# A change to a kernel

A Trainium2 kernel in Tile for eight cores. Each change is traced through the code before it is run; then its result is given, and at the end why.

## The inputs

From the reference program:

~~~python
kernel_name = 'mk_xattn_ffn_d1_seqx_r4_246e97'
~~~

The reference program's inputs, by name, type and shape, before any split over the cores:

~~~text
x: bfloat16 [2, 1024, 256]
ctx_1024: bfloat16 [2, 77, 256]
L0_xattn_Wq: bfloat16 [256, 256]
L0_xattn_bq: bfloat16 [256]
L0_xattn_Wk: bfloat16 [256, 256]
L0_xattn_bk: bfloat16 [256]
L0_ffn_Wr: bfloat16 [256, 8]
L0_ffn_W1: bfloat16 [8, 256, 1024]
L0_ffn_b1: bfloat16 [8, 1024]
L0_ffn_W2: bfloat16 [8, 1024, 256]
L0_ffn_b2: bfloat16 [8, 256]
~~~

## The kernel

This version passes the check below.

~~~python
from concourse import mybir
import concourse.bass as bass
BF = mybir.dt.bfloat16
F32 = mybir.dt.float32
I16 = mybir.dt.int16
I32 = mybir.dt.int32
ALU = mybir.AluOpType
ACTF = mybir.ActivationFunctionType
AX = mybir.AxisListType
NC8 = ("core_a", "core_b", "hbm")
L = 77
C = 96
E = 8
def input_shard_spec():
    return {"x": (None, NC8, None)}
def kernel(tc, ins, outs):
    nc = tc.nc
    x, ctx = ins["x"], ins["ctx_1024"]
    Wq, bq, Wk, bk = (ins["L0_xattn_" + n] for n in ("Wq", "bq", "Wk", "bk"))
    Wr, W1, b1, W2, b2 = (ins["L0_ffn_" + n] for n in ("Wr", "W1", "b1", "W2", "b2"))
    out = outs[0]
    V, S, G, T = nc.vector, nc.scalar, nc.gpsimd, nc.tensor
    groups = [list(range(8))]
    with (
        tc.sbuf_pool(name="sb", bufs=1) as sb,
        tc.psum_pool(name="psy", bufs=1) as psy,
        tc.psum_pool(name="ps", bufs=6) as ps,
    ):
        cnt = [0]
        def sbt(shape, dt, name):
            return sb.tile(shape, dt, name=name)
        def pst(shape, dt=F32):
            cnt[0] += 1
            return ps.tile(shape, dt, tag="ps", name=f"ps{cnt[0]}")
        def scopy(o, i):
            S.activation(o, i, ACTF.Copy)
        ms = tc.manual_schedule()
        ms.__enter__()
        xt = sbt([128, 2, 256], BF, "xt")
        ct = sbt([L, 2, 256], BF, "ct")
        wq = sbt([128, 2, 256], BF, "wq")
        wk = sbt([128, 2, 256], BF, "wk")
        wr = sbt([128, 2, 8], BF, "wr")
        rqk = sbt([4, 128], BF, "rqk")
        rb1 = sbt([64, 128], BF, "rb1")
        b2r = sbt([8, 256], BF, "b2r")
        w1 = [sbt([128, 2, 1024], BF, f"w1_{e}") for e in range(E)]
        w2 = [sbt([128, 8, 256], BF, f"w2_{e}") for e in range(E)]
        nc.sync.dma_start(out=xt[:], in_=x.rearrange("b t d -> t b d"))
        nc.scalar.dma_start(out=wk[:], in_=Wk.rearrange("(k p) d -> p k d", p=128))
        nc.sync.dma_start(out=wq[:], in_=Wq.rearrange("(k p) d -> p k d", p=128))
        nc.scalar.dma_start(out=ct[:], in_=ctx.rearrange("b t d -> t b d"))
        nc.sync.dma_start(out=rqk[0:2, :], in_=bq.rearrange("(k p) -> k p", p=128))
        nc.scalar.dma_start(out=rqk[2:4, :], in_=bk.rearrange("(k p) -> k p", p=128))
        for e in range(E):
            nc.sync.dma_start(out=w1[e][:], in_=W1[e].rearrange("(k p) f -> p k f", p=128))
            nc.sync.dma_start(out=w2[e][:], in_=W2[e].rearrange("(k p) d -> p k d", p=128))
            if e == 1:
                nc.sync.dma_start(out=b2r[:], in_=b2[:, :])
        ident = sbt([128, 128], BF, "ident")
        ones = sbt([128, 128], BF, "ones")
        zeros = sbt([128, 128], BF, "zeros")
        pw = sbt([128, 2], F32, "pw")
        mean_w = sbt([128, 128], BF, "mean_w")
        eights = sbt([128, 128], BF, "eights")
        w8f = sbt([128, 8], F32, "w8f")
        w8r = sbt([1, 8], BF, "w8r")
        upper8 = sbt([128, 128], BF, "upper8")
        slot = sbt([128, E, C], I16, "slot")
        wrc = sbt([128, 2, 8], F32, "wrc")
        wrh = sbt([128, 2, 2, 9], BF, "wrh")
        V.memset(ones[:], 1.0)
        V.memset(zeros[:], 0.0)
        V.memset(pw[:], -0.5)
        V.memset(mean_w[:], 1.0 / 256)
        V.memset(eights[:], 8.0)
        V.memset(wrh[:, 0, :, 8:9], -1.0 / 256)
        V.memset(wrh[:, 1, :, 8:9], 0.0)
        G.affine_select(out=ident[:], in_=ones[:], compare_op=ALU.is_equal, fill=0.0,
                        base=0, pattern=[[-1, 128]], channel_multiplier=1)
        nc.gpsimd.dma_start(out=wr[:], in_=Wr.rearrange("(k p) e -> p k e", p=128))
        nc.gpsimd.dma_start(out=rb1[:], in_=b1.rearrange("e (k p) -> (e k) p", p=128))
        G.iota(w8f[:], pattern=[[-1, 8]], base=8, channel_multiplier=0,
               allow_small_or_imprecise_dtypes=True)
        G.tensor_copy(w8r[:], w8f[0:1, :])
        G.affine_select(out=upper8[:], in_=eights[:], compare_op=ALU.is_gt, fill=0.0,
                        base=0, pattern=[[1, 128]], channel_multiplier=-1)
        def warm(n):
            pw_ = pst([128, 64])
            for _ in range(n):
                T.matmul(pw_[:], ones[:], ones[:, 0:64], start=True, stop=True)
        fin = sbt([128, 2, 256], BF, "fin")
        fall = sbt([128, 8, 2, 256], BF, "fall")
        st = sbt([128, 2, 6], F32, "st")
        mv = sbt([128, 2, 2], F32, "mv")
        ve = sbt([128, 2], F32, "ve")
        r1 = sbt([128, 2], F32, "r1")
        xn = sbt([128, 2, 256], BF, "xn")
        xT = sbt([128, 2, 2, 128], BF, "xT")
        A = sbt([128, 2, 256], BF, "A")
        ctxT = sbt([128, 2, 2, L], BF, "ctxT")
        bqk = sbt([128, 4], BF, "bqk")
        b1c = sbt([128, 64], BF, "b1c")
        uv = sbt([128, 4], F32, "uv")
        vb = sbt([128, 2, 128], BF, "vb")
        M = sbt([128, 2, 2, L], BF, "M")
        xnT = sbt([128, 2, 2, 128], BF, "xnT")
        warm(36)
        for b in range(2):
            V.bn_stats(st[:, b], xt[:, b])
        for b in range(2):
            V.bn_aggr(mv[:, b], st[:, b])
        V.tensor_scalar(ve[:], mv[:, :, 1], 1e-5, None, ALU.add)
        G.tensor_tensor(r1[:], ve[:], pw[:], ALU.pow)
        px = pst([128, 2, 2, 128], BF)
        for b in range(2):
            for k in range(2):
                T.transpose(px[:, b, k, :], xt[:, b, k * 128:(k + 1) * 128], ident[:])
        scopy(xT[:], px[:])
        warm(10)
        pas = [None, None]
        for m in (1, 0):
            pas[m] = pst([128, 256])
            for k in range(2):
                T.matmul(pas[m][:], wk[:, k, m * 128:(m + 1) * 128], wq[:, k, :], start=(k == 0), stop=(k == 1))
        V.tensor_scalar(A[:, 1, :], pas[1][:], 1.0 / 32, None, ALU.mult)
        S.activation(A[:, 0, :], pas[0][:], ACTF.Copy, scale=1.0 / 32)
        pr = pst([128, 4], BF)
        T.transpose(pr[:], rqk[:], ident[:4, :4])
        pc = pst([128, 2, 2, L + 1], BF)
        for k in range(2):
            for b in range(2):
                T.transpose(pc[:, k, b, 0:L], ct[:, b, k * 128:(k + 1) * 128], ident[:L, :L])
        scopy(ctxT[:], pc[:, :, :, 0:L])
        pwr = pst([128, 8])
        for k in range(2):
            T.matmul(pwr[:], mean_w[:], wr[:, k, :], start=(k == 0), stop=(k == 1))
        V.tensor_copy(bqk[:], pr[:])
        puv = pst([128, 4])
        for m in range(2):
            for k in range(2):
                T.matmul(puv[:, m:m + 1], wk[:, k, m * 128:(m + 1) * 128], bqk[:, k:k + 1], start=(k == 0), stop=(k == 1))
        for m in range(2):
            for k in range(2):
                T.matmul(puv[:, 2 + m:3 + m], wq[:, k, m * 128:(m + 1) * 128], bqk[:, 2 + k:3 + k], start=(k == 0), stop=(k == 1))
        G.tensor_scalar(xn[:, 1], xt[:, 1], mv[:, 1, 0:1], r1[:, 1:2], ALU.subtract, ALU.mult)
        V.tensor_scalar(xn[:, 0], xt[:, 0], mv[:, 0, 0:1], r1[:, 0:1], ALU.subtract, ALU.mult)
        V.tensor_scalar(uv[:], puv[:], 1.0 / 32, None, ALU.mult)
        V.tensor_tensor(wrc[:], wr[:], pwr[:].unsqueeze(1).to_broadcast([128, 2, 8]), ALU.subtract)
        V.tensor_copy(wrh[:, 0, :, 0:8], wrc[:])
        V.tensor_tensor(wrh[:, 1, :, 0:8], wrc[:], wrh[:, 0, :, 0:8], ALU.subtract)
        G.tensor_copy(vb[:], uv[:, 0:2].unsqueeze(2).to_broadcast([128, 2, 128]))
        warm(4)
        pxn = pst([128, 2, 2, 128], BF)
        for k in range(2):
            T.transpose(pxn[:, 0, k, :], xn[:, 0, k * 128:(k + 1) * 128], ident[:])
        pm = pst([128, 2, 2, L])
        for m in range(2):
            for k in range(2):
                T.matmul(pm[:, m, :, :], A[:, k, m * 128:(m + 1) * 128], ctxT[:, k, :, :], start=(k == 0), stop=(k == 1))
        for k in range(2):
            T.transpose(pxn[:, 1, k, :], xn[:, 1, k * 128:(k + 1) * 128], ident[:])
        S.activation(M[:, 0], pm[:, 0], ACTF.Identity, bias=uv[:, 2:3])
        S.activation(M[:, 1], pm[:, 1], ACTF.Identity, bias=uv[:, 3:4])
        V.tensor_copy(xnT[:], pxn[:])
        G.iota(slot[:], pattern=[[-1, E], [8, C]], base=8, channel_multiplier=0)
        g = sbt([L, 2, 2, 9], BF, "g")
        pg = pst([L, 2, 9])
        for b in range(2):
            for i in range(4):
                k, h_ = i // 2, i % 2
                T.matmul(pg[:, b, :], ctxT[:, k, b, :], wrh[:, h_, k, :], start=(i == 0), stop=(i == 3))
        warm(6)
        psc = pst([128, 2, L])
        for b in range(2):
            for k in range(2):
                T.matmul(psc[:, b], xnT[:, b, k, :], M[:, k, b, :], start=(k == 0), stop=False)
            for k in range(2):
                T.matmul(psc[:, b], vb[:, k, :], ctxT[:, k, b, :], start=False, stop=(k == 1))
        nmx = sbt([128, 2], F32, "nmx")
        Pe = sbt([128, 2, L], F32, "Pe")
        P = sbt([128, 2, L], BF, "P")
        sm = sbt([128, 2], F32, "sm")
        rs = sbt([128, 2], F32, "rs")
        PT = sbt([L, 2, 128], BF, "PT")
        V.tensor_copy(g[:, 0], pg[:])
        V.tensor_reduce(nmx[:], psc[:], AX.X, ALU.max, negate=True)
        V.tensor_tensor(g[:, 1], pg[:], g[:, 0], ALU.subtract)
        for b in range(2):
            S.activation(Pe[:, b], psc[:, b], ACTF.Exp, bias=nmx[:, b:b + 1], accum_out=sm[:, b:b + 1])
        pys = [psy.tile([128, 256], F32, name=f"py{b}") for b in range(2)]
        for b in range(2):
            T.matmul(pys[b][:], ident[:], xt[:, b], start=True, stop=False, skip_group_check=True)
        plg = pst([128, 2, 9])
        T.matmul(plg[:], zeros[:], ones[:, 0:18], start=True, stop=False, skip_group_check=True)
        for b in range(2):
            for i in range(4):
                k, h_ = i // 2, i % 2
                T.matmul(plg[:, b], xT[:, b, k, :], wrh[:, h_, k, :], start=False, stop=False, skip_group_check=True)
        warm(18)
        V.reciprocal(rs[:], sm[:])
        V.tensor_tensor(P[:], Pe[:], rs[:].unsqueeze(2).to_broadcast([128, 2, L]), ALU.mult)
        ppt = pst([L, 2, 128], BF)
        for b in range(2):
            T.transpose(ppt[:, b], P[:, b], ident[:])
        V.tensor_copy(PT[:], ppt[:])
        warm(6)
        for b in range(2):
            for h_ in range(2):
                T.matmul(plg[:, b], PT[:, b], g[:, h_, b, :], start=False, stop=(h_ == 1), skip_group_check=True)
        for b in range(2):
            T.matmul(pys[b][:], PT[:, b], ct[:, b, :], start=False, stop=False, skip_group_check=True)
        warm(20)
        lm = sbt([128, 2], F32, "lm")
        ew = sbt([128, 2, 8], F32, "ew")
        code = sbt([128, 2], F32, "code")
        oh = sbt([128, 2, 8], BF, "oh")
        ohr = sbt([128, 2, 8], F32, "ohr")
        pos = sbt([128, 2], F32, "pos")
        nmu = sbt([128, 2], F32, "nmu")
        mu = sbt([128, 2], F32, "mu")
        nmr = sbt([128, 1], F32, "nmr")
        lg = sbt([128, 2, 8], F32, "lg")
        sq = sbt([128, 256], F32, "sq")
        ssq = sbt([128, 2], F32, "ssq")
        ve2 = sbt([128, 2], F32, "ve2")
        r2 = sbt([128, 2], F32, "r2")
        h = sbt([128, 2, 256], BF, "h")
        nb2 = sbt([128, 2], F32, "nb2")
        el = sbt([128, 2, 8], F32, "el")
        pe = sbt([128, 2], F32, "pe")
        pmx = sbt([128, 2], F32, "pmx")
        ohg = sbt([128, 2, 8], BF, "ohg")
        Sm = sbt([128, 2, E, C], BF, "Sm")
        Sg = sbt([128, 2, E, C], BF, "Sg")
        V.tensor_copy(nmu[:], plg[:, :, 8])
        V.tensor_reduce(lm[:], plg[:, :, 0:8], AX.X, ALU.max)
        for b in range(2):
            S.activation(sq[:], pys[b][:], ACTF.Square, bias=nmu[:, b:b + 1], accum_out=ssq[:, b:b + 1])
        for b in range(2):
            V.scalar_tensor_tensor(ew[:, b], plg[:, b, 0:8], lm[:, b:b + 1], w8f[:], ALU.is_equal, ALU.mult)
        V.tensor_reduce(code[:], ew[:], AX.X, ALU.max)
        V.tensor_tensor(oh[:], w8f[:].unsqueeze(1).to_broadcast([128, 2, 8]),
                        code[:].unsqueeze(2).to_broadcast([128, 2, 8]), ALU.is_equal)
        V.tensor_scalar(mu[:], nmu[:], -1.0, None, ALU.mult)
        V.tensor_copy(lg[:], plg[:, :, 0:8])
        V.tensor_scalar(ve2[:], ssq[:], 1.0 / 256, 1e-5, ALU.mult, ALU.add)
        G.tensor_tensor(r2[:], ve2[:], pw[:], ALU.pow)
        prk = pst([128, 2, 8])
        T.matmul(prk[:], zeros[:], ones[:, 0:16], start=True, stop=False, skip_group_check=True)
        for b in range(2):
            T.matmul(prk[:, b], ones[0:1, :], w8r[:], start=False, stop=False, skip_group_check=True)
        T.matmul(prk[:, 1], eights[:], oh[:, 0], start=False, stop=False, skip_group_check=True)
        for b in range(2):
            T.matmul(prk[:, b], upper8[:], oh[:, b], start=False, stop=True, skip_group_check=True)
        warm(16)
        prb = pst([128, 64], BF)
        T.transpose(prb[:], rb1[:], ident[:64, :64])
        warm(24)
        for b in range(2):
            V.tensor_tensor_reduce(ohr[:, b], oh[:, b], prk[:, b], 1.0, 0.0, ALU.mult, ALU.add, pos[:, b:b + 1])
        for b in range(2):
            V.tensor_scalar(Sm[:, b], slot[:], pos[:, b:b + 1], None, ALU.is_equal)
        V.tensor_tensor(nmr[:], nmu[:, 1:2], r2[:, 1:2], ALU.mult)
        S.activation(h[:, 1], pys[1][:], ACTF.Identity, bias=nmr[:], scale=r2[:, 1:2])
        V.tensor_scalar(h[:, 0], pys[0][:], mu[:, 0:1], r2[:, 0:1], ALU.subtract, ALU.mult)
        V.scalar_tensor_tensor(nb2[:], lm[:], -1.0, r2[:], ALU.mult, ALU.mult)
        for b in range(2):
            S.activation(el[:, b], lg[:, b], ACTF.Exp, bias=nb2[:, b:b + 1], scale=r2[:, b:b + 1],
                         accum_out=pe[:, b:b + 1])
        V.tensor_copy(b1c[:], prb[:])
        hs = sbt([128, 2, E, C], BF, "hs")
        pds = {}
        for hf in range(2):
            for k in range(2):
                pd = pst([128, 4, C])
                pds[hf, k] = pd
                for b in range(2):
                    T.matmul(pd[:], h[:, b, k * 128:(k + 1) * 128], Sm[:, b, hf * 4:hf * 4 + 4, :],
                             start=(b == 0), stop=(b == 1))
        for k in range(2):
            V.tensor_copy(hs[:, k, 0:4, :], pds[0, k][:])
        STs = sbt([C, E, 2, 128], BF, "STs")
        ohT = sbt([8, 2, 128], BF, "ohT")
        def build_st(e0):
            pt_ = pst([C, 4, 2, 128], BF)
            for i in range(4):
                for b in range(2):
                    T.transpose(pt_[:, i, b, :], Sg[:, b, e0 + i, :], ident[:])
            scopy(STs[:, e0:e0 + 4], pt_[:])
        def b2_term():
            po_ = pst([8, 2, 128], BF)
            for b in range(2):
                T.transpose(po_[:, b, :], ohg[:, b], ident[:])
            scopy(ohT[:], po_[:])
            for b in range(2):
                T.matmul(pys[b][:], ohT[:, b, :], b2r[:], start=False, stop=False, skip_group_check=True)
        gls = {}
        osb = {}
        def mm1(e):
            gl = sb.tile([128, 8, C], BF, tag="gl", bufs=3, name=f"gl{e}")
            gls[e] = gl
            for hf in range(2):
                p1 = pst([128, 4, C])
                for j in range(4):
                    ft = hf * 4 + j
                    for k in range(2):
                        T.matmul(p1[:, j], w1[e][:, k, ft * 128:(ft + 1) * 128], hs[:, k, e, :],
                                 start=(k == 0), stop=(k == 1))
                z = sb.tile([128, 4, C], BF, tag="z", bufs=4, name=f"z{e}{hf}")
                V.tensor_tensor(z[:], p1[:], b1c[:, e * 8 + hf * 4:e * 8 + hf * 4 + 4].unsqueeze(2).to_broadcast([128, 4, C]), ALU.add)
                S.activation(gl[:, hf * 4:hf * 4 + 4], z[:], ACTF.Gelu)
        def mm2(e):
            p2 = pst([C, 256])
            for ft in range(8):
                T.matmul(p2[:], gls[e][:, ft], w2[e][:, ft, :], start=(ft == 0), stop=(ft == 7))
            o = sb.tile([C, 256], BF, tag="o", bufs=4, name=f"o{e}")
            osb[e] = o
            scopy(o[:], p2[:])
        def comb(e):
            for b in range(2):
                T.matmul(pys[b][:], STs[:, e, b, :], osb[e][:], start=False, stop=(e == E - 1),
                         skip_group_check=True)
        mm1(0)
        V.reciprocal(pmx[:], pe[:])
        for k in range(2):
            V.tensor_copy(hs[:, k, 4:8, :], pds[1, k][:])
        mm1(1)
        for b in range(2):
            V.tensor_scalar(ohg[:, b], oh[:, b], pmx[:, b:b + 1], None, ALU.mult)
            V.tensor_scalar(Sg[:, b], slot[:], pos[:, b:b + 1], pmx[:, b:b + 1], ALU.is_equal, ALU.mult)
        mm2(0)
        mm1(2)
        mm2(1)
        build_st(0)
        mm1(3)
        mm2(2)
        comb(0)
        comb(1)
        build_st(4)
        b2_term()
        for e in range(3, E):
            if e + 1 < E:
                mm1(e + 1)
            mm2(e)
            comb(e - 1)
        comb(E - 1)
        V.tensor_copy(fin[:, 0], pys[0][:])
        scopy(fin[:, 1], pys[1][:])
        ms.__exit__(None, None, None)
        with tc.collective(replica_groups=groups, shared_outs=[fall[:]], sems=1) as cc:
            (s2,) = cc.sems
            inc = cc.remote_dma_broadcast_einops(
                fall[:].rearrange("p r b d -> p r (b d)"), fin[:].rearrange("p b d -> p (b d)"),
                remote_sem=s2, repeat="R p f -> S p R f")
            cc.wait_inc(s2, inc, acquire=[fall[:]])
        for b in range(2):
            eng = nc.sync if b == 0 else nc.scalar
            eng.dma_start(out=out[b].rearrange("(r t) d -> t r d", t=128), in_=fall[:, :, b, :])
~~~

## The check

Each version is built for the chip and then run in the instruction-level simulator with its race detector on. The run must end, and the outputs must be finite and agree with the reference within bounds. A version can fail by a data race, a semaphore race, a deadlock, NaN or inf, wrong values, a read of memory that it has not written, or a refusal by the build. The simulator fills memory that was never written with NaN and refuses most reads of bytes that still belong to an earlier tile. Tile gives a tile its slot at its first write; tiles of one tag take their slots in the order in which the code first writes them, while other ready work may be reordered; a deadlock over slots is found when the kernel is built.

## Change 1, to the kernel above

~~~diff
--- before.py
+++ after.py
@@ -1,5 +1,6 @@
 from concourse import mybir
-import concourse.bass as bass
+from concourse.libnrt import PhysicalAddress, logical_to_physical_core_id
+from concourse.replica_groups import get_dma_mask_from_physical
 BF = mybir.dt.bfloat16
 F32 = mybir.dt.float32
 I16 = mybir.dt.int16
@@ -57,6 +58,7 @@
             nc.sync.dma_start(out=w2[e][:], in_=W2[e].rearrange("(k p) d -> p k d", p=128))
             if e == 1:
                 nc.sync.dma_start(out=b2r[:], in_=b2[:, :])
+        pid = nc.sync.partition_id()
         ident = sbt([128, 128], BF, "ident")
         ones = sbt([128, 128], BF, "ones")
         zeros = sbt([128, 128], BF, "zeros")
@@ -349,11 +351,21 @@
         scopy(fin[:, 1], pys[1][:])
         ms.__exit__(None, None, None)
         with tc.collective(replica_groups=groups, shared_outs=[fall[:]], sems=1) as cc:
-            (s2,) = cc.sems
-            inc = cc.remote_dma_broadcast_einops(
-                fall[:].rearrange("p r b d -> p r (b d)"), fin[:].rearrange("p b d -> p (b d)"),
-                remote_sem=s2, repeat="R p f -> S p R f")
-            cc.wait_inc(s2, inc, acquire=[fall[:]])
-        for b in range(2):
-            eng = nc.sync if b == 0 else nc.scalar
-            eng.dma_start(out=out[b].rearrange("(r t) d -> t r d", t=128), in_=fall[:, :, b, :])
+            (s0,) = cc.sems
+            for arm in tc.SwitchCoreId([mybir.EngineType.Pool], n=128):
+                rank = arm.logical % 8
+                root = PhysicalAddress.from_phys(
+                    logical_to_physical_core_id(arm.logical - rank, arm.node_id_4), node_id=arm.pa.node_id)
+                mask = get_dma_mask_from_physical(arm.pa.phys, root.phys)
+                cc.remote_dma(
+                    fall[:, rank].rearrange("p b d -> p (b d)"), fin[:].rearrange("p b d -> p (b d)"),
+                    remote_sem=s0, pid=root.pnc, routing_id=root.rid, dma_engine_mask=mask)
+                if rank == 0:
+                    total = sum(
+                        get_dma_mask_from_physical(
+                            logical_to_physical_core_id(arm.logical + r, arm.node_id_4), root.phys).bit_count()
+                        for r in range(8))
+                    cc.wait_inc(s0, total, acquire=[fall[:]])
+        with tc.If(pid == 0):
+            for b in range(2):
+                nc.sync.dma_start(out=out[b].rearrange("(r t) d -> t r d", t=128), in_=fall[:, :, b, :])
~~~

### Trace

1. Hunks in order.
 - Imports: `import concourse.bass as bass` goes; `PhysicalAddress`, `logical_to_physical_core_id` and `get_dma_mask_from_physical` arrive.
 - After the weight loads: `pid = nc.sync.partition_id()`, a value on the sync queue, inside the manual schedule.
 - Tail: the broadcast of `fin` into every core's `fall` is replaced by one `cc.remote_dma` per core into `fall[:, rank]` of a root; the wait on the one collective semaphore moves into the arm `rank == 0`.
 - Stores: the two `out` DMAs move under `tc.If(pid == 0)`, both on `nc.sync`.
 No PSUM bank, pool tag or tile shape changes.

2. Removed import. Is `bass.` used anywhere? The printed kernel uses `mybir`, `tc`, `nc` and the enums only; no line contains `bass.`. The name is unused, so its removal is harmless.

3. `pid`. It is produced on sync after the weight DMAs and read on sync at the `If`. Both stores in the block are sync DMAs, so the second one moving from `nc.scalar` keeps the block to one issuing engine. `pid == 0` must mean the same core as `rank == 0`. Ranks come from `arm.logical % 8`; with eight cores in `groups = [list(range(8))]`, partition id 0 is member 0, and logical 0 gives rank 0. If the group started at another logical number that is a multiple of 8, the rank would still be 0 for its first core. The two conditions name the same core.

4. Rank arithmetic. Logical 0: rank 0, root logical 0. Logical 3: rank 3, root 3 - 3 = 0. Logical 7: rank 7, root 0. Logical 8, an arm not taken here: rank 0, root 8. `n=128` covers all arms, and only one runs per core. The root address carries `node_id=arm.pa.node_id`, and eight logical cores lie on one chip by the hierarchy, so all have the same node.

5. Shapes. `fall` is `[128, 8, 2, 256]`; `fall[:, rank]` is `[128, 2, 256]`, rearranged to `[128, 512]`. `fin` is `[128, 2, 256]`, rearranged to `[128, 512]`. Both are BF, 1024 bytes per partition. Rank 0 lands in bytes 0 to 1023, rank 3 in 3072 to 4095, rank 7 in 7168 to 8191 of each partition. The eight destinations are disjoint and cover `fall` completely; no element is named twice. The layout in `out` is `(r t)` with r taken from `fall[:, :, b, :]`, so slice r holds tokens r*128 onwards, which is the shard core r held in `xt` if sharding follows rank order, the order the previous einops slot `R` also used.

6. Semaphore count. Each sender uses the engines in `mask = get_dma_mask_from_physical(arm.pa.phys, root.phys)`. The root adds the bit counts of the same function for logical + 0 up to logical + 7 towards `root.phys`. On the root `root.phys` is its own address, and on sender 5 `arm.pa.phys` should equal the physical id of logical 5. The arguments pair up term by term. Could the increment per DMA be 16, as for a local DMA? The Trainium skill states that a participating engine's last descriptor is a strongly ordered +1 write, after that engine's data. For a remote DMA confined to a mask, one +1 per set bit is the matching count. The local top-up by the issuing sequencer or the SWDGE rule of all sixteen engines is described for ordinary DMAs; how `cc.remote_dma` treats it is not printed. The explicit `dma_engine_mask` and the `bit_count()` sum are consistent with each other, and nothing printed contradicts them.

7. Can the wait pass early? One semaphore takes eight senders, but the threshold is the sum of all increments, so it passes only after every engine of every sender has landed. The partial-count hazard of two in-flight DMAs on one semaphore needs a wait below the full sum. There is one wait, at the full sum, with no second wave. No other increment meets it.

8. Is root's `fall` ready when peers write? It is allocated with `bufs=1` under its own name and has no earlier writer or reader in the kernel. `shared_outs=[fall[:]]` still declares it to the collective, which covers the ready handshake. `fin` is written by `V.tensor_copy(fin[:, 0], pys[0][:])` and `scopy(fin[:, 1], pys[1][:])`, and read as the operand of each arm's DMA, which Tile tracks.

9. Non-root cores: do they wait for something that never comes? Ranks 1 to 7 issue a send and skip `wait_inc`. Their own `s0` receives nothing and nobody waits for it. The root receives from all eight, itself included. No cycle forms. `fin` is not rewritten after the send, so no overwrite threatens a send in flight.

10. Order between the Pool wait and the sync store on the root. `cc.wait_inc(s0, total, acquire=[fall[:]])` stands in an arm of `SwitchCoreId` on Pool; the store of `fall` follows outside. `acquire` registers the wait as the access that makes `fall` valid, and the stores read `fall`, so Tile puts a dependency from the block to the sync DMA. Instructions inside a control block are scheduled as one unit, so the dependency attaches to the block. That closes the data race question.

11. Unwritten reads. On ranks 1 to 7 `fall` is never written. Does a core there read it? Both stores stand under `tc.If(pid == 0)`, so the read does not execute. The guard is essential and present.

12. `out` on ranks 1 to 7. Nothing writes it there now. In the passing version all eight cores wrote all of `out` with no ordering between cores; had it been one shared tensor, those writes would be unordered accesses to the same DRAM. So `out` is most likely one copy per core. Whether the check compares every copy or the first core's copy is not printed. If every copy is compared, the seven others hold unwritten memory, NaN by the simulator's fill. The diff restructures the whole tail around a root, and the kernel declares only an input shard spec, leaving `out` whole.

13. DMA legality. Source and destination are SBUF with dim 0 as partitions and a contiguous last run of 512 elements. Each `out` store keeps its earlier shape, 128 partitions by 8 by 256, on sync. The Trainium skill warns of remote writes beside crossbar transposes; all transposes here are TensorE ones, so that warning does not apply.

14. Weighing. Slices, counts, ready handshake and guard agree. The riskiest new access is the root's store of `fall`, closed by `cc.wait_inc(s0, total, acquire=[fall[:]])` at the full sum. The largest open point is step 12: unwritten copies of `out` on seven cores, which would surface as NaN if they were compared. Next comes the builder's handling of the wait inside a single arm. The forecast is a pass, held with moderate confidence.

Verdict before the run: it passes the check (chance of passing: 60 in 100).

### Result

The version passed the check.

## Why change 1 passed

A near version read memory that it had not written, or went out of bounds:

~~~text
concourse.bass_interp.WorkerFailure: Worker process crashed during simulation: 2 (exit code 1), 8 (exit code 1)
Worker 2 raised RuntimeError: Attempt to read data for sbuf tensor fall_178 (id: 43) accessed memory that's uninitialized
(The other workers' errors are in this exception's `raised`, and on stderr.)
~~~

From that version to this one:

~~~diff
--- before.py
+++ after.py
@@ -59,4 +59,5 @@
             if e == 1:
                 nc.sync.dma_start(out=b2r[:], in_=b2[:, :])
+        pid = nc.sync.partition_id()
         ident = sbt([128, 128], BF, "ident")
         ones = sbt([128, 128], BF, "ones")
@@ -366,5 +367,5 @@
                         for r in range(8))
                     cc.wait_inc(s0, total, acquire=[fall[:]])
-        for b in range(2):
-            eng = nc.sync if b == 0 else nc.scalar
-            eng.dma_start(out=out[b].rearrange("(r t) d -> t r d", t=128), in_=fall[:, :, b, :])
+        with tc.If(pid == 0):
+            for b in range(2):
+                nc.sync.dma_start(out=out[b].rearrange("(r t) d -> t r d", t=128), in_=fall[:, :, b, :])
~~~

The change turns a broadcast into a gather, so only the root's `fall` is filled: all eight `cc.remote_dma` calls target `root`, and ranks 1 to 7 receive nothing. The place most easily broken is the store that reads `fall[:, :, b, :]`. In the near version it stood unguarded, and the message reads "Worker 2 raised RuntimeError: Attempt to read data for sbuf tensor fall_178 (id: 43) accessed memory that's uninitialized". The lines that differ add `pid = nc.sync.partition_id()`, put both stores under `with tc.If(pid == 0):` and move the second store to `nc.sync`; the guard is what removes the read on the other cores. The rule, that a DMA's read of never-written SBUF memory fails, comes from the check's text and the message.

On the root, `cc.wait_inc(s0, total, acquire=[fall[:]])` protects the read. It executes nothing itself: it declares the count, and later accesses to `fall` wait for it. It stands in one arm only; a dependent after the join waits for the largest count over the arms, and the join pads the others up to it. The root therefore stores after `total`, and ranks 1 to 7, whose `s0` gets no remote increment, do not hang. `total` sums the mask bits of all eight senders, matching the masks passed as `dma_engine_mask`.

The trace in hindsight. Step 11 decided it: on ranks 1 to 7 "`fall` is never written", and the guard keeps the read from executing. The near version's message confirms that.

Step 10 is false in "the Pool wait": without `block_collective=True`, `wait_inc` puts no wait on Pool; later accesses to `fall` carry it. Its "the dependency attaches to the block" is false too: the stores wait for the announced count, not for the end of the block. Its conclusion that the data race is closed stands. Step 9 is false in "nobody waits for it": every announced count is waited for at the end of the kernel, and ranks 1 to 7 get through only because the join pads their arms up to it.

The byte ranges in step 5 recount correctly. Step 6 rested on an unprinted increment rule, and step 12 guessed about the copies of `out`. The pass settles that the count is met and that leaving `out` unwritten by seven cores does not fail this check; it does not show whether `out` has one copy per core. Neither says anything about a chip.

To carry over. When a broadcast becomes a gather to one root, check that every later read of the gathered buffer is confined to the root, and that a count announced in one arm covers the reader after the join.
